# A change to a kernel

A Trainium2 kernel in raw Bass. Each change is traced through the code before it is run; then its result is given, and at the end why.

## The inputs

The reference program's inputs, by name, type and shape:

~~~text
L0_attn_x: float32 [4, 512, 128]
L0_attn_ln_g: float32 [128]
L0_attn_ln_b: float32 [128]
L0_attn_mh_g: float32 [8, 64]
L0_attn_mh_b: float32 [8, 64]
L0_attn_W_up_l: float32 [256, 128]
L0_attn_b_up_l: float32 [256]
L0_attn_W_up_r: float32 [512, 128]
L0_attn_b_up_r: float32 [512]
L0_attn_W_down: float32 [128, 512]
L0_attn_b_down: float32 [128]
L0_attn_conv_w: float32 [4]
L0_attn_conv_b: float32 []
L0_attn_W_skip: float32 [512, 256]
L0_attn_b_skip: float32 [512]
L0_attn_W_i: float32 [8, 256]
L0_attn_b_i: float32 [8]
L0_attn_W_f: float32 [8, 256]
L0_attn_b_f: float32 [8]
L0_attn_W_o: float32 [512, 256]
L0_attn_b_o: float32 [512]
L0_attn_W_q: float32 [512, 256]
L0_attn_b_q: float32 [512]
L0_attn_W_k: float32 [512, 256]
L0_attn_b_k: float32 [512]
L0_attn_W_v: float32 [512, 256]
L0_attn_b_v: float32 [512]
L0_ffn_w_router: float32 [128, 8]
L0_ffn_w1: float32 [8, 128, 512]
L0_ffn_b1: float32 [8, 512]
L0_ffn_w2: float32 [8, 512, 128]
L0_ffn_b2: float32 [8, 128]
~~~

## The kernel

This version passes the check below. Parts that the changes do not touch are left out, as marked.

~~~python
from contextlib import ExitStack
import concourse.bass as bass
from concourse import mybir
F32 = mybir.dt.float32
BF16 = mybir.dt.bfloat16
I32 = mybir.dt.int32
U32 = mybir.dt.uint32
ALU = mybir.AluOpType
ACT = mybir.ActivationFunctionType
AX_X = mybir.AxisListType.X
P = 128
D = 128
NT = 16
NB = 4
NC = 4
S = NC * P
NE = 8
F = 512
FC = F // P
# ... lines 20 to 23 left out
H = 8
HD = 64
HID = H * HD
NP_ = H // 2
CAP = 15.0
NEG = -1.0e30
CONST = {}
# ... lines 31 to 33 left out
    CONST[_n] = (_at, _w)
    _at += _w
NCONST = _at
COL = {"g": 0, "b": 1, "bshift": 2, "bul": 10, "bq": 12, "bk": 16, "bif": 20}
NCOL = 21
# ... lines 39 to 42 left out
        self.eng, self.sem, self.base, self.n = eng, sem, 0, 0
    def did(self, ins):
        ins.then_inc(self.sem, 1)
        self.n += 1
    def do(self, ins):
        self.did(ins)
        self.eng.wait_ge(self.sem, self.base + self.n)
    def settle(self):
        self.eng.wait_ge(self.sem, self.base + self.n)
    def loop(self, i, per):
        self.before = self.base + self.n
# ... lines 54 to 57 left out
def macaron(nc, x, consts, colpack, rowpack, w_router, w1, w2, b2, wul, wult, wurt, wqt, wkt, wskt, wvt, wot,
# ... lines 59 to 63 left out
    with ExitStack() as ctx:
        def sb(name, shape, dt=F32):
            return ctx.enter_context(nc.sbuf_tensor(name, shape, dt))
        def sem(name):
            return ctx.enter_context(nc.semaphore(name))
        bank = [ctx.enter_context(nc.psum_tensor(f"bank{i}", [P, 512], F32)) for i in range(8)]
        X = sb("X", [P, NT, D])
        K = sb("K", [P, NCONST])
        COLS = sb("COLS", [P, NCOL])
        ROWS = sb("ROWS", [P, NROW])
# ... lines 74 to 80 left out
        WURT = sb("WURT", [P, HID])
        WQT = sb("WQT", [P, 2, HID])
        WKT = sb("WKT", [P, 2, HID])
        WSKT = sb("WSKT", [P, 2, HID])
        WVT = sb("WVT", [P, 2, HID])
        WOT = sb("WOT", [P, 2, HID])
        WVF = sb("WVF", [P, HID])
        WOF = sb("WOF", [P, HID])
        WIFT = sb("WIFT", [P, 2, 40])
        WDT = sb("WDT", [P, FC, D])
        HBX = sb("HBX", [P, 2])
        BSH = sb("BSH", [P, 2, 4])
        IDB = sb("IDB", [P, P], BF16)
# ... lines 94 to 100 stand in the diff
            a, w = CONST[name]
            return K[:, a:a + w]
        def row(name, w):
            return ROWS[:, ROW[name]:ROW[name] + w]
        def col(name, i=0, lo=0, hi=P):
            return COLS[lo:hi, COL[name] + i:COL[name] + i + 1]
        ident = const("ident")
# ... lines 108 to 129 left out
        HT = sb("HT", [P, 2, FC, P])
        YB = sb("YB", [P, RING, D])
        QKT = sb("QKT", [P, 8, 512])
        QT, KT = QKT[:, 0:4, :], QKT[:, 4:8, :]
# ... lines 134 to 139 left out
        XT = sb("XT", [P, 512])
        YH = XNT[:, 0:2, :]
        TH = XNT[:, 2:4, :]
        XC = sb("XC", [P, 2, 512])
# ... lines 144 to 146 left out
        GT = sb("GT", [96, 512])
        MM = sb("MM", [H, 512])
        MMID = sb("MMID", [H, 512], BF16)
        M3 = sb("M3", [72, 512], BF16)
        MIN = sb("MIN", [H, NC + 1])
# ... lines 152 to 178 stand in the diff
        fill_made, slots_filled, out_stored = sem("fill_made"), sem("slots_filled"), sem("out_stored")
        dve_step, pool_step = sem("dve_step"), sem("pool_step")
        def per_ffn(name):
            return [sem(f"{name}_{f}") for f in range(2)]
        def per_ffn_ring(name, n=RING):
            return [[sem(f"{name}_{f}_{i}") for i in range(n)] for f in range(2)]
# ... lines 185 to 194 left out
        folds_ready, fold_full, fold_copied = sem("folds_ready"), sem("fold_full"), sem("fold_copied")
        attn_consts = sem("attn_consts")
        a_var, a_rstd, z_ready, u_ready = sem("a_var"), sem("a_rstd"), sem("z_ready"), sem("u_ready")
        a_var2, a_rstd2, ubd_ready = sem("a_var2"), sem("a_rstd2"), sem("ubd_ready")
        pj_full, pj_free = sem("pj_full"), [sem(f"pj_free_{i}") for i in range(2)]
        tr_full, tr_free = sem("tr_full"), sem("tr_free")
# ... lines 201 to 207 stand in the diff
        TR, DM = bank[2], bank[3]
# ... lines 209 to 226 stand in the diff
            return tr_full, tr_at(b, use)
        block = ctx.enter_context(nc.Block())
        def over_blocks(eng, turn):
# ... lines 230 to 278 left out
        def _(pool):
# ... lines 280 to 302 left out
            def norms(b):
                pool.wait_ge(a_var, b + 1)
                g.tensor_tensor(LA[:, 5, :], LA[:, 4, :], MHALF[:, 0:4], ALU.pow).then_inc(a_rstd, 1)
                pool.wait_ge(a_var2, b + 1)
                g.tensor_tensor(LA[:, 8, :], LA[:, 7, :], MHALF[:, 0:4], ALU.pow).then_inc(a_rstd2, 1)
                pool.wait_ge(z_ready, b + 1)
                g.tensor_tensor(UB[:, :, :], UB[:, :, :],
                                row("bdown", D).unsqueeze(1).to_broadcast([P, 4, D]), ALU.add).then_inc(ubd_ready, 1)
            def head_norm(b, c):
# ... lines 312 to 314 left out
                step.do(g.tensor_tensor(H2[:, :, :], H2[:, :, :],
                                        HS[:, 3, :].unsqueeze(2).to_broadcast([P, H, HD]), ALU.mult))
                step.do(g.tensor_tensor(H2[:, :, :], H2[:, :, :],
# ... lines 318 to 324 stand in the diff
                    norms(b + 1)
                for c in range(1, NC):
                    head_norm(b, c)
# ... lines 328 to 337 left out
        def _(act):
# ... lines 339 to 343 left out
            def ffn(f):
# ... lines 345 to 356 left out
                def relu(k, j):
                    act.wait_ge(h_full[f], 2 * k + 1)
                    for c in range(2):
                        ins = a.activation(HT[:, j % 2, c, :], bank[2 + j % 2][:, c * P:(c + 1) * P], ACT.Relu,
                                           bias=W1R[:, j % 2, F + c:F + c + 1])
# ... lines 362 to 371 left out
            def head_in(b):
                act.wait_ge(pj_full, b * NPJ + 1)
                a.activation(XT[:, :], PJ[0][:, :], ACT.Identity, scale=col("g"), bias=col("b")).then_inc(pj_free[0], 1)
            def head_silu(b):
                act.wait_ge(xc_ready, b + 1)
                for j in range(2):
                    act.wait_ge(pj_full, b * NPJ + 2 + j)
                    a.activation(YH[:, j, :], PJ[(1 + j) % 2][:, :], ACT.Identity, scale=0.5,
                                 bias=HBX[:, j:j + 1]).then_inc(pj_free[(1 + j) % 2], 1)
                act.wait_ge(*pj_read_at(b, 1))
                act.wait_ge(*pj_read_at(b, 2))
                a.activation(TH, YH, ACT.Tanh).then_inc(tanh_ready, 1)
            def head_gates(b):
                act.wait_ge(pj_full, b * NPJ + 4)
# ... lines 386 to 461 stand in the diff
            ffn(1)
        @block.tensor
        def _(pe):
            t_ = nc.tensor
            def mm(o, l, r, start=True, stop=True):
                return t_.matmul(o, l, r, start=start, stop=stop, skip_group_check=True)
# ... lines 468 to 535 left out
            def pj_wait(b, u):
                pe.wait_ge(pj_free[u % 2], b * (NPJ // 2) + u // 2 + 1)
                return PJ[u % 2]
            def tr_wait(b, use):
                pe.wait_ge(tr_free, tr_at(b, use))
                return TR
            def head_z(b):
                pe.wait_ge(z_ready, b + 1)
                dst = pj_wait(b, 0)
                for j in range(4):
                    ins = t_.transpose(dst[:, j * P:(j + 1) * P], ZB[:, j, :], ident)
                ins.then_inc(pj_full, 1)
            def head_x(b):
# ... lines 549 to 662 stand in the diff
            ffn(1)
        @block.vector
        def _(dve):
            v = nc.vector
            step = Steps(dve, dve_step)
            do, did = step.do, step.did
            def bc(ap, shape):
                return ap.unsqueeze(len(ap.shape)).to_broadcast(shape)
# ... lines 671 to 782 left out
            def attn_setup():
# ... lines 784 to 790 left out
                did(v.tensor_copy(SEL3[:, :], const("sel")[0:72, :]))
# ... lines 792 to 803 left out
                did(v.tensor_scalar(WKT[:, :, :], WKT[:, :, :], HD ** -0.5, None, ALU.mult))
                did(v.tensor_scalar(COLS[:, COL["bk"]:COL["bk"] + 4], COLS[:, COL["bk"]:COL["bk"] + 4],
                                    HD ** -0.5, None, ALU.mult))
# ... lines 807 to 813 stand in the diff
                    did(v.tensor_tensor(row(name, HID), bank[5 + 2 * i][:, :], row(name, HID), ALU.add))
                rows = ROWS[0:1, 0:4 * HID]
# ... lines 816 to 827 stand in the diff
                dve.wait_ge(attn_consts, 1)
            def norms(b):
                for j in range(4):
# ... lines 831 to 833 left out
                v.tensor_scalar(LA[:, 4, :], LA[:, 3, :], 1e-5, None, ALU.add).then_inc(a_var, 1)
# ... lines 835 to 840 left out
                v.tensor_tensor(UB[:, :, :], UB[:, :, :], bc(LA[:, 5, :], [P, 4, D]), ALU.mult).then_inc(u_ready, 1)
                dve.wait_ge(u_ready, b + 1)
                dve.wait_ge(a_rstd2, b + 1)
                v.tensor_tensor(ZB[:, :, :], UB[:, :, :], bc(LA[:, 8, :], [P, 4, D]), ALU.mult).then_inc(z_ready, 1)
            def add_u(b):
                xs = X[:, bass.ds(b * 4, 4), :]
                dve.wait_ge(ubd_ready, b + 1)
                do(v.tensor_tensor(xs, xs, UB[:, :, :], ALU.add))
            def silu(b):
                dve.wait_ge(tanh_ready, b + 1)
                v.scalar_tensor_tensor(out=XC[:, :, :], in0=TH, scalar=1.0, in1=YH,
                                       op0=ALU.add, op1=ALU.mult).then_inc(xc_ready, 1)
# ... lines 853 to 859 stand in the diff
                do(v.scalar_tensor_tensor(out=GT[0:H, :], in0=TIF[0:H, :], scalar=CAP, in1=FS[:, :],
                                          op0=ALU.mult, op1=ALU.subtract))
                for c in range(NC):
                    at = slice(c * P, (c + 1) * P)
                    do(v.tensor_tensor_scan(MM[:, at], GT[0:H, at], GT[0:H, at], MIN[:, c:c + 1], ALU.max, ALU.max))
# ... lines 865 to 928 stand in the diff
                                          op0=ALU.add, op1=ALU.mult))
                do(v.tensor_reduce(HS[:, 0, :], H2[:, :, :], AX_X, ALU.add))
                do(v.tensor_scalar(HS[:, 0, :], HS[:, 0, :], 1.0 / HD, None, ALU.mult))
                v.tensor_tensor(H2[:, :, :], H2[:, :, :], bc(HS[:, 0, :], [P, H, HD]), ALU.subtract)\
                 .then_inc(cen_ready, 1)
            def variance(b, c):
                dve.wait_ge(sq_ready, b * NC + c + 1)
                do(v.tensor_reduce(HS[:, 1, :], SQ[:, :, :], AX_X, ALU.add))
                v.tensor_scalar(HS[:, 2, :], HS[:, 1, :], 1.0 / HD, 1e-6, ALU.mult, ALU.add).then_inc(hvar_ready, 1)
# ... lines 938 to 995 stand in the diff
            step.looped(NB - 1)
            sequence(NB - 1, True)
            dve.wait_ge(*tr_read_at(NB - 1, "d3"))
            ffn(1)
def _shape_constants(np):
    k = np.zeros((P, NCONST), np.float32)
    def put(name, a):
        at, w = CONST[name]
# ... lines 1004 to 1029 left out
    cols = np.zeros((P, NCOL), np.float32)
# ... lines 1031 to 1039 left out
    rows = np.concatenate([a["b_v"], a["b_o"], a["b_up_r"], a["b_skip"], a["mh_b"].ravel(), a["mh_g"].ravel(),
                           a["b_down"], a["conv_w"], a["conv_b"].reshape(1)])
    gates = np.zeros((P, 2, 40), np.float32)
# ... lines 1043 to 1061 left out
~~~

## The check

Each version is built for the chip and then run in the instruction-level simulator with its race detector on. The run must end, and the outputs must be finite and agree with the reference within bounds. A version can fail by a data race, a semaphore race, a deadlock, NaN or inf, wrong values, a read of memory that it has not written, or a refusal by the build. The simulator fills memory that was never written with NaN and refuses most reads of bytes that still belong to an earlier tile.

## Change 1, to the kernel above

~~~diff
--- before.py
+++ after.py
@@ -94,7 +94,8 @@
         MASKB = sb("MASKB", [P, 512], BF16)
         BULB = sb("BULB", [P, 2, P])
         BIAS3 = sb("BIAS3", [65, 4 * HID], BF16)
-        BMID = sb("BMID", [1, 4 * HID], BF16)
+        SK23 = sb("SK23", [P, 2, HID])
+        BMID = SK23[0:1, :, :].rearrange("p i n -> p (i n)").bitcast(BF16)
         ONES3 = sb("ONES3", [65, P], BF16)
         SEL3 = sb("SEL3", [72, H * P], BF16)
         def const(name):
@@ -152,27 +153,32 @@
         G3 = sb("G3", [H, NC])
         G3M = sb("G3M", [H, NC, NP_])
         AC = sb("AC", [P, NC, H])
-        E12 = sb("E12", [P, NC, 2, H])
+        EW = sb("EW", [P, NC, H])
         DEC = sb("DEC", [P, NC, NP_])
-        KW = sb("KW", [P, H, HD])
-        VX = sb("VX", [P, H, HD + 1])
+        MINM = sb("MINM", [H, NC, NP_])
+        MINB = sb("MINB", [P, NC, NP_])
+        E1 = sb("E1", [P, NP_, P])
+        QS = sb("QS", [P, NP_, P])
+        KW = sb("KW", [P, 2, H, HD])
+        VX = sb("VX", [P, 2, H, HD + 1])
         RTH = sb("RTH", [P, HID])
         xn_flat = XN[:, :, :].rearrange("p t w -> p (t w)")
         OT = xn_flat[:, 0:2 * HID].rearrange("p (i n) -> p i n", i=2)
-        GR = xn_flat[:, 2 * HID:4 * HID].rearrange("p (i n) -> p i n", i=2)
-        SK = HT[:, :, :, :].rearrange("p i c t -> p i (c t)")
+        sel_at = CONST["sel"][0]
+        GR = [xn_flat[:, 2 * HID:3 * HID], xn_flat[:, 3 * HID:4 * HID],
+              K[:, sel_at:sel_at + HID], K[:, sel_at + HID:sel_at + 2 * HID]]
+        SK = [HT[:, i, :, :].rearrange("p c t -> p (c t)") for i in range(2)] + [SK23[:, i, :] for i in range(2)]
         DT = WVT[:, :, :].rearrange("p i (m t) -> p i m t", t=P)
         PT = WOT[:, :, :].rearrange("p i (m t) -> p i m t", t=P)
         w1r_flat = W1R[:, :, :].rearrange("p i n -> p (i n)")
         H2 = w1r_flat[:, 0:HID].rearrange("p (h d) -> p h d", h=H)
         SQ = w1r_flat[:, HID:2 * HID].rearrange("p (h d) -> p h d", h=H)
         CS = sb("CS", [P, NP_, HD + 1])
-        HN = sb("HN", [P, H, HD + 1])
-        DN = sb("DN", [P, 2, H])
+        DN = sb("DN", [P, 2, 2, NP_])
         HS = sb("HS", [P, 4, H])
         OUT = sb("OUT", [P, HID])
         OUTT = sb("OUTT", [P, FC, P])
-        CREDIT = sb("CREDIT", [1, 9])
+        CREDIT = sb("CREDIT", [1, 10])
         x_loaded = [sem(f"x_loaded_{q}") for q in range(4)]
         consts_loaded, cols_loaded = sem("consts_loaded"), sem("cols_loaded")
         ffn_loaded, attn_loaded = sem("ffn_loaded"), sem("attn_loaded")
@@ -201,7 +207,7 @@
         tanh_ready, xc_ready, rows_ready = sem("tanh_ready"), sem("xc_ready"), sem("rows_ready")
         rth_ready, m3_ready = sem("rth_ready"), sem("m3_ready")
         dm_full, decay_ready, st_full, pt_ready = sem("dm_full"), sem("decay_ready"), sem("st_full"), sem("pt_ready")
-        hv_full, hv_read, cs_ready = sem("hv_full"), sem("hv_read"), sem("cs_ready")
+        hv_full, hv_read, cs_ready, qs_ready = sem("hv_full"), sem("hv_read"), sem("cs_ready"), sem("qs_ready")
         cen_ready, sq_ready, hvar_ready = sem("cen_ready"), sem("sq_ready"), sem("hvar_ready")
         hn_ready, outg_ready = sem("hn_ready"), sem("outg_ready")
         PJ = bank[0:2]
@@ -209,18 +215,14 @@
         SB = bank[4:6]
         NB_ = bank[6:8]
         NPJ = 12 + 4 * NC
-        TR_USES = ["g", "k0", "o-1", "d-1", "u0", "k1", "u1", "k2", "o0", "d0", "u2", "k3", "o1", "d1", "o2", "d2"]
+        TR_USES = ["g", "k0", "k1", "u0", "k2", "u1", "o0", "d0", "k3", "u2", "o1", "d1", "o2", "d2", "o3", "d3"]
         NTR = len(TR_USES)
         def pj_use(c, what):
             return 12 + 4 * c + "vors".index(what)
         def pj_read_at(b, u):
             return pj_free[u % 2], b * (NPJ // 2) + u // 2 + 2
         def tr_at(b, use):
-            last = use in ("o3", "d3")
-            n = TR_USES.index(use[0] + "-1" if last else use) + 1
-            if isinstance(b, int) and (use in ("g", "k0") and b == 0 or last and b == NB - 1):
-                return b * NTR + n if b == 0 else (b + 1) * NTR + n - 4
-            return (b + last) * NTR + n - 2
+            return b * NTR + TR_USES.index(use) + 1
         def tr_read_at(b, use):
             return tr_free, tr_at(b, use) + 1
         def tr_full_at(b, use):
@@ -318,7 +320,7 @@
                                         row("mhg", HID).rearrange("p (h d) -> p h d", h=H), ALU.mult))
                 pool.wait_ge(*pj_read_at(b, pj_use(c, "s")))
                 g.tensor_tensor(H2[:, :, :].rearrange("p h d -> p (h d)"), H2[:, :, :].rearrange("p h d -> p (h d)"),
-                                SK[:, c % 2, :], ALU.add).then_inc(hn_ready, 1)
+                                SK[c], ALU.add).then_inc(hn_ready, 1)
             def sequence(b, last):
                 head_norm(b, 0)
                 if not last:
@@ -386,76 +388,101 @@
                 a.activation(TIF[0:H, :], PJ[1][0:H, :], ACT.Tanh, scale=1.0 / CAP, bias=col("bif", 0, 0, H))
                 a.activation(TIF[32:32 + H, :], PJ[1][32:32 + H, :], ACT.Tanh, scale=1.0 / CAP,
                              bias=col("bif", 0, 32, 32 + H)).then_inc(pj_free[1], 1)
-            def head_qk(b):
-                for m in range(8):
-                    act.wait_ge(pj_full, b * NPJ + 5 + m)
-                    a.activation(QKT[:, m, :], PJ[m % 2][:, :], ACT.Identity, bias=col("bq", m))\
-                     .then_inc(pj_free[m % 2], 1)
+            def head_qk(b, m):
+                act.wait_ge(pj_full, b * NPJ + 5 + m)
+                a.activation(QKT[:, m, :], PJ[m % 2][:, :], ACT.Identity, bias=col("bq", m))\
+                 .then_inc(pj_free[m % 2], 1)
+            def head_columns(b):
                 act.wait_ge(*tr_full_at(b, "g"))
-                cols = TR[:, 0:NC * 96].rearrange("p (c q r) -> p c q r", c=NC, q=3)
-                a.activation(AC[:, :, :], cols[:, :, 0, 0:H], ACT.Copy)
-                a.activation(E12[:, :, :, :], cols[:, :, 1:3, 0:H], ACT.Exp)
-                a.activation(DEC[:, :, :], TR[:, 384:384 + NC * NP_].rearrange("p (c m) -> p c m", c=NC), ACT.Exp)\
-                    .then_inc(tr_free, 1)
+                cols = TR[:, 0:NC * 96].rearrange("p (c r) -> p c r", c=NC)
+                per_chunk = TR[:, 384:384 + 2 * NC * NP_].rearrange("p (i c m) -> p i c m", i=2, c=NC)
+                a.activation(AC[:, :, :], cols[:, :, 0:H], ACT.Copy)
+                a.activation(EW[:, :, :], cols[:, :, 64:64 + H], ACT.Exp)
+                a.activation(MINB[:, :, :], per_chunk[:, 1], ACT.Copy)
+                a.activation(DEC[:, :, :], per_chunk[:, 0], ACT.Exp).then_inc(tr_free, 1)
                 act.wait_ge(*tr_read_at(b, "g"))
-            def take(b, c):
-                act.wait_ge(pj_full, b * NPJ + pj_use(c, "v") + 1)
-                a.activation(VX[:, :, 0:HD], PJ[0][:, :].rearrange("p (h d) -> p h d", h=H), ACT.Copy)\
-                    .then_inc(pj_free[0], 1)
-                act.wait_ge(pj_full, b * NPJ + pj_use(c, "o") + 1)
-                a.activation(OT[:, c % 2, :], PJ[1][:, :], ACT.Tanh, scale=0.5).then_inc(pj_free[1], 1)
-                act.wait_ge(pj_full, b * NPJ + pj_use(c, "r") + 1)
-                a.activation(RTH[:, :], PJ[0][:, :], ACT.Tanh, scale=0.5).then_inc(rth_ready, 1)
-                act.wait_ge(pj_full, b * NPJ + pj_use(c, "s") + 1)
-                if not (isinstance(b, int) and b * NC + c == 0):
-                    act.wait_ge(hn_ready, b * NC + c)
-                a.activation(SK[:, c % 2, :], PJ[1][:, :], ACT.Copy).then_inc(pj_free[1], 1)
-            def decays(b, c):
+            def take(b, c, what):
+                u = pj_use(c, what)
+                act.wait_ge(pj_full, b * NPJ + u + 1)
+                if what == "v":
+                    a.activation(VX[:, c % 2, :, 0:HD], PJ[0][:, :].rearrange("p (h d) -> p h d", h=H), ACT.Copy)\
+                        .then_inc(pj_free[0], 1)
+                elif what == "o":
+                    a.activation(OT[:, c % 2, :], PJ[1][:, :], ACT.Tanh, scale=0.5).then_inc(pj_free[1], 1)
+                elif what == "r":
+                    a.activation(RTH[:, :], PJ[0][:, :], ACT.Tanh, scale=0.5).then_inc(rth_ready, 1)
+                else:
+                    a.activation(SK[c], PJ[1][:, :], ACT.Copy).then_inc(pj_free[1], 1)
+            def decays(b, c, hf):
                 n = b * NC + c
                 act.wait_ge(pt_ready, 2 * n + 1)
-                for hf in range(2):
-                    act.wait_ge(dm_full, 2 * n + hf + 1)
-                    for m in range(4):
-                        h = 2 * m + hf
-                        ins = a.activation(DT[:, hf, m, :], DM[:, m * P:(m + 1) * P], ACT.Exp, bias=AC[:, c, h:h + 1])
-                    ins.then_inc(decay_ready, 1)
+                act.wait_ge(dm_full, 3 * n + hf + 1)
+                for m in range(4):
+                    h = 2 * m + hf
+                    ins = a.activation(DT[:, hf, m, :], DM[:, m * P:(m + 1) * P], ACT.Exp, bias=AC[:, c, h:h + 1])
+                ins.then_inc(decay_ready, 1)
+            def state_decays(b, c):
+                n = b * NC + c
+                act.wait_ge(qs_ready, n + 1)
+                act.wait_ge(dm_full, 3 * n + 3)
+                for m in range(4):
+                    ins = a.activation(E1[:, m, :], DM[:, m * P:(m + 1) * P], ACT.Exp, bias=MINB[:, c, m:m + 1])
+                ins.then_inc(decay_ready, 1)
             def squares(b, c):
                 act.wait_ge(cen_ready, b * NC + c + 1)
                 a.activation(SQ[:, :, :], H2[:, :, :], ACT.Square).then_inc(sq_ready, 1)
             def out_t(b, c):
                 act.wait_ge(*tr_full_at(b, f"o{c}"))
                 a.activation(OUTT[:, :, :].rearrange("p m t -> p (m t)"), TR[:, :], ACT.Copy).then_inc(tr_free, 1)
+            def chunk(b, c, last):
+                nxt = (b, c + 1) if c < NC - 1 else None
+                decays(b, c, 0)
+                if c >= 2:
+                    out_t(b, c - 2)
+                if nxt:
+                    take(*nxt, "v")
+                if c:
+                    squares(b, c - 1)
+                decays(b, c, 1)
+                if nxt:
+                    take(*nxt, "o")
+                state_decays(b, c)
+                if nxt:
+                    take(*nxt, "r")
+                    take(*nxt, "s")
+                elif not last:
+                    head_gates(b + 1)
+                if c == 2 and not last:
+                    head_in(b + 1)
+                    head_silu(b + 1)
             def sequence(b, last):
-                decays(b, 0)
-                take(b, 1)
-                decays(b, 1)
-                squares(b, 0)
-                take(b, 2)
-                out_t(b, 0)
-                decays(b, 2)
-                squares(b, 1)
-                take(b, 3)
+                for c in range(NC):
+                    chunk(b, c, last)
                 if not last:
-                    head_in(b + 1)
-                out_t(b, 1)
+                    for m in range(3):
+                        head_qk(b + 1, m)
+                squares(b, 3)
                 if not last:
-                    head_silu(b + 1)
-                decays(b, 3)
-                squares(b, 2)
+                    head_qk(b + 1, 3)
                 out_t(b, 2)
                 if not last:
-                    head_gates(b + 1)
-                squares(b, 3)
+                    for m in range(4, 8):
+                        head_qk(b + 1, m)
+                    take(b + 1, 0, "v")
+                out_t(b, 3)
                 if not last:
-                    head_qk(b + 1)
-                    take(b + 1, 0)
-                out_t(b, 3)
+                    for what in "ors":
+                        take(b + 1, 0, what)
+                    head_columns(b + 1)
             ffn(0)
             head_in(0)
             head_silu(0)
             head_gates(0)
-            head_qk(0)
-            take(0, 0)
+            for m in range(8):
+                head_qk(0, m)
+            for what in "vors":
+                take(0, 0, what)
+            head_columns(0)
             with act.Fori(0, NB - 1) as b:
                 sequence(b, False)
             sequence(NB - 1, True)
@@ -549,114 +576,166 @@
                 pe.wait_ge(*pj_read_at(b, 0))
                 for j in range(2):
                     mm(pj_wait(b, 1 + j)[:, :], WCT[:, j * P:(j + 1) * P], XT[:, :]).then_inc(pj_full, 1)
-            def head_rest(b):
+            def head_gates(b):
                 pe.wait_ge(xc_ready, b + 2)
                 dst = pj_wait(b, 3)
                 for j in range(2):
                     ins = mm(dst[0:40, :], WIFT[:, j, :], XC[:, j, :], j == 0, j == 1)
                 ins.then_inc(pj_full, 1)
-                for w, u0 in ((WQT, 4), (WKT, 8)):
-                    for m in range(4):
-                        dst = pj_wait(b, u0 + m)
-                        for j in range(2):
-                            ins = mm(dst[:, :], w[:, j, m * P:(m + 1) * P], XC[:, j, :], j == 0, j == 1)
-                        ins.then_inc(pj_full, 1)
+            def head_qk(b, w, u0, between=None):
+                for m in range(4):
+                    if m == 1 and between:
+                        between()
+                    dst = pj_wait(b, u0 + m)
+                    for j in range(2):
+                        ins = mm(dst[:, :], w[:, j, m * P:(m + 1) * P], XC[:, j, :], j == 0, j == 1)
+                    ins.then_inc(pj_full, 1)
+            def head_columns(b):
                 pe.wait_ge(rows_ready, b + 1)
                 dst = tr_wait(b, "g")
                 for c in range(NC):
                     t_.transpose(dst[:, c * 96:(c + 1) * 96], GT[:, c * P:(c + 1) * P], ident[0:96, 0:96])
-                mm(dst[:, 384:384 + NC * NP_], const("decl")[0:H, :], G3M[:, :, :].rearrange("p c m -> p (c m)"))\
-                    .then_inc(tr_full, 1)
-            def project(b, c):
-                at = slice(c * P, (c + 1) * P)
+                for i, per_chunk in enumerate((G3M, MINM)):
+                    ins = mm(dst[:, 384 + i * NC * NP_:384 + (i + 1) * NC * NP_], const("decl")[0:H, :],
+                             per_chunk[:, :, :].rearrange("p c m -> p (c m)"))
+                ins.then_inc(tr_full, 1)
+            def k_tokens(b, c):
                 if c == 0:
                     pe.wait_ge(*pj_read_at(b, 10))
                     pe.wait_ge(*pj_read_at(b, 11))
                 dst = tr_wait(b, f"k{c}")
                 for m in range(4):
-                    ins = t_.transpose(dst[:, m * P:(m + 1) * P], KT[:, m, at], ident)
+                    ins = t_.transpose(dst[:, m * P:(m + 1) * P], KT[:, m, c * P:(c + 1) * P], ident)
                 ins.then_inc(tr_full, 1)
-                for i, (what, parts) in enumerate((("v", [(XT[:, at], WVF[:, :])]), ("o", [(XT[:, at], WOF[:, :])]),
-                                                   ("r", [(XT[:, at], WURT[:, :])]),
-                                                   ("s", [(XC[:, j, at], WSKT[:, j, :]) for j in range(2)]))):
-                    dst = pj_wait(b, pj_use(c, what))
-                    mm(dst[:, :], ONES3[:, :], BIAS3[:, i * HID:(i + 1) * HID], True, False)
-                    for x_, w_ in parts:
-                        ins = mm(dst[:, :], x_, w_, False, x_ is parts[-1][0])
-                    ins.then_inc(pj_full, 1)
-            def attend(b, c):
-                n = b * NC + c
+            def project(b, c, what):
                 at = slice(c * P, (c + 1) * P)
-                if c == 0:
-                    pe.wait_ge(m3_ready, b + 1)
-                    pe.wait_ge(*tr_read_at(b, "g"))
+                i = "vors".index(what)
+                parts = {"v": [(XT[:, at], WVF[:, :])], "o": [(XT[:, at], WOF[:, :])], "r": [(XT[:, at], WURT[:, :])],
+                         "s": [(XC[:, j, at], WSKT[:, j, :]) for j in range(2)]}[what]
+                dst = pj_wait(b, pj_use(c, what))
+                mm(dst[:, :], ONES3[:, :], BIAS3[:, i * HID:(i + 1) * HID], True, False)
+                for x_, w_ in parts:
+                    ins = mm(dst[:, :], x_, w_, False, x_ is parts[-1][0])
+                ins.then_inc(pj_full, 1)
+            def decays(b, c, hf):
+                pe.wait_ge(decay_ready, 3 * (b * NC + c) + hf + 1)
+                mm(DM[:, :], IDB[:, :], MASKB[:, :], True, False)
+                for m in range(4):
+                    h = 2 * m + hf
+                    ins = mm(DM[:, m * P:(m + 1) * P], SEL3[:, h * P:(h + 1) * P], M3[:, c * P:(c + 1) * P],
+                             False, m == 3)
+                ins.then_inc(dm_full, 1)
+            def state_decays(b, c):
+                pe.wait_ge(decay_ready, 3 * (b * NC + c) + 3)
+                for m in range(4):
+                    ins = mm(DM[:, m * P:(m + 1) * P], SEL3[:, 2 * m * P + HD:2 * m * P + HD + P],
+                             M3[:, c * P:(c + 1) * P])
+                ins.then_inc(dm_full, 1)
+            def scores(b, c):
                 for hf in range(2):
                     rows = slice(hf * HD, (hf + 1) * HD)
-                    pe.wait_ge(decay_ready, 2 * n + hf + 1)
-                    mm(DM[:, :], IDB[:, :], MASKB[:, :], True, False)
                     for m in range(4):
-                        h = 2 * m + hf
-                        ins = mm(DM[:, m * P:(m + 1) * P], SEL3[:, h * P:(h + 1) * P], M3[:, at], False, m == 3)
-                    ins.then_inc(dm_full, 1)
-                    pe.wait_ge(hv_read, 2 * n + 1)
-                    for m in range(4):
-                        ins = mm(SB[hf][:, m * P:(m + 1) * P], KT[rows, m, at], QT[rows, m, at])
+                        ins = mm(SB[hf][:, m * P:(m + 1) * P], KT[rows, m, c * P:(c + 1) * P],
+                                 QT[rows, m, c * P:(c + 1) * P])
                     ins.then_inc(st_full, 1)
+            def from_state(b, c):
+                n = b * NC + c
                 if c == 0:
                     pe.wait_ge(cs_ready, b + 1)
                 else:
                     pe.wait_ge(*tr_read_at(b, f"u{c - 1}"))
+                pe.wait_ge(hv_read, n + 1)
+                pe.wait_ge(qs_ready, n + 2)
                 for hf in range(2):
                     rows = slice(hf * HD, (hf + 1) * HD)
                     for m in range(4):
-                        mm(NB_[hf][:, m * 65:(m + 1) * 65], QT[rows, m, at], CS[rows, m, :])
+                        mm(NB_[hf][:, m * 65:(m + 1) * 65], QS[rows, m, :], CS[rows, m, :], m == 0, False)
+            def to_state(b, c):
                 pe.wait_ge(*pj_read_at(b, pj_use(c, "v")))
-                if c < NC - 1:
-                    pe.wait_ge(*tr_read_at(b, f"k{c}"))
-                    dst = tr_wait(b, f"u{c}")
-                    for h in range(H):
-                        rows = slice((h % 2) * HD, (h % 2 + 1) * HD)
-                        ins = mm(dst[rows, (h // 2) * 65:(h // 2 + 1) * 65], KW[:, h, :], VX[:, h, :])
-                    ins.then_inc(tr_full, 1)
+                pe.wait_ge(*tr_read_at(b, f"k{c}"))
+                dst = tr_wait(b, f"u{c}")
+                for h in range(H):
+                    rows = slice((h % 2) * HD, (h % 2 + 1) * HD)
+                    ins = mm(dst[rows, (h // 2) * 65:(h // 2 + 1) * 65], KW[:, c % 2, h, :], VX[:, c % 2, h, :])
+                ins.then_inc(tr_full, 1)
+            def values(b, c):
+                pe.wait_ge(*pj_read_at(b, pj_use(c, "v")))
                 for hf in range(2):
-                    pe.wait_ge(pt_ready, 2 * n + hf + 2)
+                    pe.wait_ge(pt_ready, 2 * (b * NC + c) + hf + 2)
                     for m in range(4):
-                        ins = mm(SB[hf][:, m * 65:(m + 1) * 65], PT[:, hf, m, :], VX[:, 2 * m + hf, :])
+                        ins = mm(NB_[hf][:, m * 65:(m + 1) * 65], PT[:, hf, m, :], VX[:, c % 2, 2 * m + hf, :],
+                                 False, True)
                     ins.then_inc(hv_full, 1)
-            def finish(b, c):
+            def transpose_out(b, c):
                 pe.wait_ge(outg_ready, b * NC + c + 2)
                 dst = tr_wait(b, f"o{c}")
                 for m in range(4):
                     ins = t_.transpose(dst[:, m * P:(m + 1) * P], OUT[:, m * P:(m + 1) * P], ident)
                 ins.then_inc(tr_full, 1)
+            def down_out(b, c):
                 dst = tr_wait(b, f"d{c}")
                 for m in range(4):
                     ins = mm(dst[:, 0:D], OUTT[:, m, :], WDT[:, m, :], m == 0, m == 3)
                 ins.then_inc(tr_full, 1)
+            def chunk(b, c, last):
+                more = c < NC - 1
+                if c == 0:
+                    pe.wait_ge(m3_ready, b + 1)
+                decays(b, c, 0)
+                scores(b, c)
+                if c >= 2:
+                    transpose_out(b, c - 2)
+                if more:
+                    project(b, c + 1, "v")
+                decays(b, c, 1)
+                if c >= 2:
+                    down_out(b, c - 2)
+                if more:
+                    project(b, c + 1, "o")
+                    k_tokens(b, c + 1)
+                state_decays(b, c)
+                if more:
+                    project(b, c + 1, "r")
+                    project(b, c + 1, "s")
+                elif not last:
+                    head_gates(b + 1)
+                if c == 2 and not last:
+                    head_z(b + 1)
+                from_state(b, c)
+                if more:
+                    to_state(b, c)
+                if c == 2 and not last:
+                    head_x(b + 1)
+                values(b, c)
             def sequence(b, last):
-                attend(b, 0)
-                project(b, 1)
-                attend(b, 1)
-                project(b, 2)
-                finish(b, 0)
-                attend(b, 2)
-                project(b, 3)
-                if not last:
-                    head_z(b + 1)
-                finish(b, 1)
-                if not last:
-                    head_x(b + 1)
-                attend(b, 3)
-                finish(b, 2)
-                if not last:
-                    head_rest(b + 1)
-                    project(b + 1, 0)
-                finish(b, 3)
+                for c in range(NC):
+                    chunk(b, c, last)
+                if last:
+                    for c in (2, 3):
+                        transpose_out(b, c)
+                        down_out(b, c)
+                    return
+                head_qk(b + 1, WQT, 4)
+                transpose_out(b, 2)
+                head_qk(b + 1, WKT, 8, lambda: down_out(b, 2))
+                project(b + 1, 0, "v")
+                transpose_out(b, 3)
+                project(b + 1, 0, "o")
+                down_out(b, 3)
+                project(b + 1, 0, "r")
+                project(b + 1, 0, "s")
+                head_columns(b + 1)
+                k_tokens(b + 1, 0)
             ffn(0)
             head_z(0)
             head_x(0)
-            head_rest(0)
-            project(0, 0)
+            head_gates(0)
+            head_qk(0, WQT, 4)
+            head_qk(0, WKT, 8)
+            for what in "vors":
+                project(0, 0, what)
+            head_columns(0)
+            k_tokens(0, 0)
             with pe.Fori(0, NB - 1) as b:
                 sequence(b, False)
             sequence(NB - 1, True)
@@ -807,7 +886,7 @@
                 did(v.tensor_scalar(WDT[:, :, :], WDT[:, :, :], 0.5, None, ALU.mult))
                 did(v.tensor_scalar(col("bif"), col("bif"), 1.0 / CAP, None, ALU.mult))
                 did(v.tensor_tensor(row("bsk", HID), row("bsk", HID), row("mhb", HID), ALU.add))
-                did(v.memset(VX[:, :, :], 1.0))
+                did(v.memset(VX[:, :, :, :], 1.0))
                 did(v.memset(GT[:, :], 0.0))
                 for i, name in enumerate(("bv", "bo")):
                     dve.wait_ge(fold_full, 2 * i + 2)
@@ -816,12 +895,12 @@
                 step.settle()
                 do(v.tensor_copy(BIAS3[0:1, :], rows))
                 do(v.tensor_tensor(rows, rows, BIAS3[0:1, :], ALU.subtract))
-                do(v.tensor_copy(BMID[:, :], rows))
-                did(v.tensor_copy(BIAS3[32:33, :], BMID[:, :]))
-                do(v.tensor_tensor(rows, rows, BMID[:, :], ALU.subtract))
+                do(v.tensor_copy(BMID, rows))
+                did(v.tensor_copy(BIAS3[32:33, :], BMID))
+                do(v.tensor_tensor(rows, rows, BMID, ALU.subtract))
                 did(v.tensor_copy(BIAS3[64:65, :], rows))
                 for i, s in enumerate((*pj_free, tr_free, xc_ready, pt_ready, decay_ready, hv_read,
-                                       outg_ready, hn_ready)):
+                                       outg_ready, hn_ready, qs_ready)):
                     v.memset(CREDIT[:, i:i + 1], 0.0).then_inc(s, 1)
                 step.settle()
                 v.memset(MIN[:, :], 0.0).then_inc(attn_consts, 1)
@@ -853,7 +932,7 @@
             def reset_state():
                 did(v.memset(CS[:, :, 0:HD], 0.0))
                 v.memset(CS[:, :, HD:HD + 1], 1.0).then_inc(cs_ready, 1)
-            def gates(b):
+            def gate_scans(b):
                 dve.wait_ge(*pj_read_at(b, 3))
                 do(v.tensor_scalar(F15[:, :], TIF[32:32 + H, :], CAP, None, ALU.mult))
                 do(v.tensor_tensor_scan(FS[:, :], const("reset")[0:H, :], F15[:, :], 0.0, ALU.mult, ALU.add))
@@ -865,64 +944,64 @@
                     if c < NC - 1:
                         last = slice((c + 1) * P - 1, (c + 1) * P)
                         do(v.tensor_tensor(MIN[:, c + 1:c + 2], FS[:, last], MM[:, last], ALU.add))
+            def gate_rows(b):
                 m4 = MM[:, :].rearrange("p (c t) -> p c t", c=NC)
                 a4 = GT[0:H, :].rearrange("p (c t) -> p c t", c=NC)
-                did(v.tensor_tensor(GT[32:32 + H, :].rearrange("p (c t) -> p c t", c=NC),
-                                    bc(MIN[:, 0:NC], [H, NC, P]), m4, ALU.subtract))
                 did(v.tensor_tensor(GT[64:64 + H, :].rearrange("p (c t) -> p c t", c=NC), a4,
                                     bc(m4[:, :, P - 1], [H, NC, P]), ALU.subtract))
                 do(v.tensor_tensor(G3[:, :], MIN[:, 0:NC], m4[:, :, P - 1], ALU.subtract))
-                v.tensor_tensor(G3M[:, :, :], bc(G3[:, :], [H, NC, NP_]),
-                                const("decr")[0:H, :].unsqueeze(1).to_broadcast([H, NC, NP_]), ALU.mult)\
-                    .then_inc(rows_ready, 1)
+                heads = const("decr")[0:H, :].unsqueeze(1).to_broadcast([H, NC, NP_])
+                did(v.tensor_tensor(G3M[:, :, :], bc(G3[:, :], [H, NC, NP_]), heads, ALU.mult))
+                do(v.tensor_tensor(MINM[:, :, :], bc(MIN[:, 0:NC], [H, NC, NP_]), heads, ALU.mult))
+                v.memset(CREDIT[:, 0:1], 0.0).then_inc(rows_ready, 1)
                 do(v.tensor_copy(M3[0:H, :], MM[:, :]))
                 do(v.tensor_tensor(MM[:, :], MM[:, :], M3[0:H, :], ALU.subtract))
                 do(v.tensor_copy(MMID[:, :], MM[:, :]))
                 did(v.tensor_copy(M3[32:32 + H, :], MMID[:, :]))
                 do(v.tensor_tensor(MM[:, :], MM[:, :], MMID[:, :], ALU.subtract))
                 v.tensor_copy(M3[64:64 + H, :], MM[:, :]).then_inc(m3_ready, 1)
-            def take(b, c):
+            def take_k(b, c):
                 if c == 0:
                     dve.wait_ge(*tr_read_at(b, "g"))
                 dve.wait_ge(*tr_full_at(b, f"k{c}"))
-                v.tensor_tensor(KW[:, :, :], TR[:, :].rearrange("p (h d) -> p h d", h=H),
-                                bc(E12[:, c, 1, :], [P, H, HD]), ALU.mult).then_inc(tr_free, 1)
+                v.tensor_tensor(KW[:, c % 2, :, :], TR[:, :].rearrange("p (h d) -> p h d", h=H),
+                                bc(EW[:, c, :], [P, H, HD]), ALU.mult).then_inc(tr_free, 1)
+            def take_r(b, c):
                 dve.wait_ge(rth_ready, b * NC + c + 1)
-                if not (isinstance(b, int) and b * NC + c == 0):
-                    dve.wait_ge(outg_ready, b * NC + c)
-                v.scalar_tensor_tensor(out=GR[:, c % 2, :], in0=RTH[:, :], scalar=1.0, in1=PJ[0][:, :],
+                v.scalar_tensor_tensor(out=GR[c], in0=RTH[:, :], scalar=1.0, in1=PJ[0][:, :],
                                        op0=ALU.add, op1=ALU.mult).then_inc(pj_free[0], 1)
-            def weigh(b, c):
+            def weigh(b, c, hf):
                 n = b * NC + c
-                for hf in range(2):
-                    dve.wait_ge(st_full, 2 * n + hf + 1)
-                    dve.wait_ge(decay_ready, 2 * n + hf + 2)
-                    v.tensor_tensor(PT[:, hf, :, :].rearrange("p m t -> p (m t)"), SB[hf][:, :],
-                                    DT[:, hf, :, :].rearrange("p m t -> p (m t)"), ALU.mult).then_inc(pt_ready, 1)
-            def collect(b, c):
+                dve.wait_ge(st_full, 2 * n + hf + 1)
+                dve.wait_ge(decay_ready, 3 * n + hf + 2)
+                v.tensor_tensor(PT[:, hf, :, :].rearrange("p m t -> p (m t)"), SB[hf][:, :],
+                                DT[:, hf, :, :].rearrange("p m t -> p (m t)"), ALU.mult).then_inc(pt_ready, 1)
+            def scale_q(b, c):
                 n = b * NC + c
-                hn = HN[:, :, :].rearrange("p (m two) d -> p two m d", two=2)
-                e1 = E12[:, c, 0, :].rearrange("p (m two) -> p two m", two=2)
+                dve.wait_ge(decay_ready, 3 * n + 4)
+                v.tensor_tensor(QS[:, :, :], QT[:, :, c * P:(c + 1) * P], E1[:, :, :], ALU.mult).then_inc(qs_ready, 1)
+            def new_state(b, c):
+                dve.wait_ge(*tr_full_at(b, f"u{c}"))
+                if c == 0:
+                    dve.wait_ge(cs_ready, b + 1)
+                do(v.tensor_tensor(CS[:, :, :], CS[:, :, :], bc(DEC[:, c, :], [P, NP_, HD + 1]), ALU.mult))
+                v.tensor_tensor(CS[:, :, :], CS[:, :, :], TR[:, 0:260].rearrange("p (m d) -> p m d", m=4),
+                                ALU.add).then_inc(tr_free, 1)
+                dve.wait_ge(*tr_read_at(b, f"u{c}"))
+            def centre(b, c):
+                n = b * NC + c
+                sums = [NB_[hf][:, 0:260].rearrange("p (m d) -> p m d", m=4) for hf in range(2)]
+                h2 = H2[:, :, :].rearrange("p (m two) d -> p two m d", two=2)
                 for hf in range(2):
                     dve.wait_ge(hv_full, 2 * n + hf + 1)
-                    do(v.tensor_tensor(hn[:, hf], NB_[hf][:, 0:260].rearrange("p (m d) -> p m d", m=4),
-                                       bc(e1[:, hf], [P, 4, HD + 1]), ALU.mult))
-                    v.tensor_tensor(hn[:, hf], hn[:, hf], SB[hf][:, 0:260].rearrange("p (m d) -> p m d", m=4),
-                                    ALU.add).then_inc(hv_read, 1)
-                if c < NC - 1:
-                    dve.wait_ge(*tr_full_at(b, f"u{c}"))
-                    if c == 0:
-                        dve.wait_ge(cs_ready, b + 1)
-                    do(v.tensor_tensor(CS[:, :, :], CS[:, :, :], bc(DEC[:, c, :], [P, NP_, HD + 1]), ALU.mult))
-                    v.tensor_tensor(CS[:, :, :], CS[:, :, :], TR[:, 0:260].rearrange("p (m d) -> p m d", m=4),
-                                    ALU.add).then_inc(tr_free, 1)
-                    dve.wait_ge(*tr_read_at(b, f"u{c}"))
-            def centre(b, c):
-                n = b * NC + c
-                dve.wait_ge(hv_read, 2 * n + 3)
-                do(v.tensor_scalar(DN[:, 0, :], HN[:, :, HD], 1.0, 2.0, ALU.max, ALU.mult))
-                do(v.reciprocal(DN[:, 1, :], DN[:, 0, :]))
-                do(v.tensor_tensor(H2[:, :, :], HN[:, :, 0:HD], bc(DN[:, 1, :], [P, H, HD]), ALU.mult))
+                    did(v.tensor_scalar(DN[:, 0, hf, :], sums[hf][:, :, HD], 1.0, 2.0, ALU.max, ALU.mult))
+                step.settle()
+                do(v.reciprocal(DN[:, 1, :, :], DN[:, 0, :, :]))
+                did(v.tensor_tensor(h2[:, 0], sums[0][:, :, 0:HD], bc(DN[:, 1, 0, :], [P, NP_, HD]), ALU.mult))
+                step.settle()
+                v.tensor_tensor(h2[:, 1], sums[1][:, :, 0:HD], bc(DN[:, 1, 1, :], [P, NP_, HD]), ALU.mult)\
+                 .then_inc(hv_read, 1)
+                dve.wait_ge(hv_read, n + 2)
                 dve.wait_ge(*pj_read_at(b, pj_use(c, "o")))
                 flat = H2[:, :, :].rearrange("p h d -> p (h d)")
                 do(v.scalar_tensor_tensor(out=flat, in0=OT[:, c % 2, :], scalar=1.0, in1=flat,
@@ -938,58 +1017,61 @@
             def gate(b, c):
                 dve.wait_ge(hn_ready, b * NC + c + 2)
                 dve.wait_ge(*pj_read_at(b, pj_use(c, "r")))
-                v.tensor_tensor(OUT[:, :], H2[:, :, :].rearrange("p h d -> p (h d)"), GR[:, c % 2, :], ALU.mult)\
+                if c:
+                    dve.wait_ge(*tr_full_at(b, f"o{c - 1}"))
+                v.tensor_tensor(OUT[:, :], H2[:, :, :].rearrange("p h d -> p (h d)"), GR[c], ALU.mult)\
                  .then_inc(outg_ready, 1)
             def update_x(b, c):
                 dve.wait_ge(*tr_full_at(b, f"d{c}"))
                 t = X[:, bass.ds(b * 4 + c, 1), :].rearrange("p a d -> p (a d)")
                 v.tensor_tensor(t, t, TR[:, 0:D], ALU.add).then_inc(tr_free, 1)
+            def chunk(b, c, last):
+                more = c < NC - 1
+                weigh(b, c, 0)
+                if c:
+                    variance(b, c - 1)
+                if c >= 2:
+                    update_x(b, c - 2)
+                if more:
+                    take_k(b, c + 1)
+                weigh(b, c, 1)
+                scale_q(b, c)
+                if more:
+                    take_r(b, c + 1)
+                    new_state(b, c)
+                if c:
+                    gate(b, c - 1)
+                if c == 2 and not last:
+                    silu(b + 1)
+                centre(b, c)
+                if c == 1 and not last:
+                    norms(b + 1)
             def sequence(b, last):
-                weigh(b, 0)
-                collect(b, 0)
-                take(b, 1)
-                centre(b, 0)
-                weigh(b, 1)
-                variance(b, 0)
-                collect(b, 1)
-                gate(b, 0)
-                take(b, 2)
-                if not last:
-                    norms(b + 1)
-                centre(b, 1)
-                update_x(b, 0)
-                weigh(b, 2)
-                variance(b, 1)
-                collect(b, 2)
-                gate(b, 1)
-                take(b, 3)
-                if not last:
-                    add_u(b + 1)
-                centre(b, 2)
-                update_x(b, 1)
-                weigh(b, 3)
-                variance(b, 2)
-                collect(b, 3)
+                for c in range(NC):
+                    if c == 3 and not last:
+                        add_u(b + 1)
+                    chunk(b, c, last)
                 if not last:
                     reset_state()
-                    silu(b + 1)
-                gate(b, 2)
-                centre(b, 3)
+                    gate_scans(b + 1)
+                variance(b, 3)
                 update_x(b, 2)
                 if not last:
-                    gates(b + 1)
-                variance(b, 3)
-                if not last:
-                    take(b + 1, 0)
+                    gate_rows(b + 1)
                 gate(b, 3)
                 update_x(b, 3)
+                if not last:
+                    take_k(b + 1, 0)
+                    take_r(b + 1, 0)
             ffn(0)
             add_u(0)
             reset_state()
             silu(0)
-            gates(0)
-            take(0, 0)
-            PER = 72
+            gate_scans(0)
+            gate_rows(0)
+            take_k(0, 0)
+            take_r(0, 0)
+            PER = 69
             with dve.Fori(0, NB - 1) as b:
                 step.loop(b, PER)
                 sequence(b, False)
~~~

### Trace

1. The hunks in order.
- BMID becomes a BF16 view of new SK23.
- E12 and HN go. EW, MINM, MINB, E1, QS arrive. KW and VX double. GR and SK become four slots each, two GR slots inside const "sel". DN is reshaped, CREDIT grows to 10.
- Semaphore qs_ready is added.
- TR_USES is reordered and tr_at simplified.
- Pool reads `SK[c]`.
- ACT: head_qk per m, head_columns, take split, state_decays, chunk order.
- PE: state_decays through DM, from_state and values both into NB_, new order.
- DVE setup: VX memset, BMID, one more credit.
- DVE: gate_scans/gate_rows, take_k/take_r, scale_q, new_state, centre on PSUM, PER 72 to 69.

2. Aliases. SK23 on one partition is 2*512 fp32, or 2048 BF16, which is 4*HID. BMID is read only in setup, before attn_consts; ACT first writes SK23 in `take(b, 2, "s")`, behind pj_full, which is behind the credits. SEL3 is `[72, H * P]` copied from `const("sel")[0:72, :]`, so sel is 1024 wide, exactly two HID slots. The copy is settled in setup, before DVE's `take_r(0, 2)` overwrites it. No other printed line reads sel; the left-out lines are not guessed at.

3. Credits. `(*pj_free, tr_free, xc_ready, pt_ready, decay_ready, hv_read, outg_ready, hn_ready, qs_ready)` is 2+8 = 10 columns, matching CREDIT.

4. PER. gates loses one `did` (GT rows 32) and gains G3M and MINM: +1. collect's two `do` per chunk go: -8. The CS `do` stays three. centre went from 6 counted steps to 7 (two DN, reciprocal, h2[0], flat, reduce, scale): +4. 72+1-8+4 = 69, which agrees.

5. TR order. PE issues g, k0; chunk 0: k1, u0; chunk 1: k2, u1; chunk 2: o0, d0, k3, u2; chunk 3: o1, d1; then o2, d2, o3, d3. This equals TR_USES. With one credit, g of block 0 waits for 1, and use n waits for all earlier reads.

6. PJ order. Uses 0 to 27 are issued in order: z and conv of b+1 in chunk 2 after s3 (27), gates in chunk 3, then q, k, and chunk 0's v o r s. Does head_z in chunk 2 block DVE? It needs r3 read; `take_r(b, 3)` precedes `new_state(b, 2)` on DVE, and its rth_ready comes from ACT after state_decays(2), whose dm_full is already issued. No cycle. z_ready comes from `norms(b + 1)` at the end of DVE chunk 1, and pool reaches its norms after head_norm(b,0), which needs only variance(b,0) from DVE chunk 1.

7. Deadlock at chunk 2. DVE's update_x(0) needs d0; PE's down_out(0) needs out_t(0), which ACT runs before take v. ACT's squares(1) needs centre(1), already done. PE's k3 needs update_x(0), which DVE runs before take_k(3). gate(1) needs o0, issued early. silu(b+1) needs ACT's head_silu, which needs head_x; PE reaches it after to_state(2), without needing silu or centre(2). This closes.

8. Deadlock at the block end. PE: q0..q3, o2, k0, d2, k1..k3, v, o3, o, d3, r, s, g, k tokens. ACT: qk0..2, squares(3), qk3, out_t(2), qk4..7, v, out_t(3), o, r, s, columns. q3 (use 7) needs use 5 read, done by ACT m=1. k0 (use 8) needs use 6, ACT m=2, before squares. d2 needs out_t(2). o3 needs gate(3), reached on DVE after gate_scans (ACT head_gates, chunk 3), variance(3), update_x(2) and gate_rows. g needs update_x(3). No cycle. The last block drops the b+1 parts on every engine consistently.

9. DM and decay_ready. PE waits `3 * (b * NC + c) + hf + 1`; with the credit, n=0 gives 1, 2, 3, and n=5 gives 16, 17, 18, each meaning every earlier DM use has been read. ACT waits dm_full 3n+1, 3n+2, 3n+3. weigh waits 3n+2 and 3n+3, scale_q 3n+4. DT reuse: pt_ready 2n+1. E1 reuse: qs_ready n+1. All count correctly.

10. scores lost its hv_read wait. Can it overwrite SB while weigh(n-1) reads? PE's own values(n-1) waited `pt_ready` 2(n-1)+3, meaning both weighs had completed. Closed. Values no longer writes SB.

11. NB_ accumulation. from_state uses `m == 0, False`: the first clears the bank's bits and m=1..3 find them clear and overwrite; values then adds with start False. The Trainium skill's PSUM page allows exactly this, one first_mm per bank and quadrant with groups on disjoint columns; all outputs cover 128 partitions. The two row tiles go to different banks, so that page's row-tile warning is not met. centre reads NB_[0] after hv_full 2n+1, while PE can write only NB_[1]; the next from_state waits `hv_read, n + 1`, incremented by the last NB_ reader after a settle of the other readers.

12. State scaling. `2 * m * P + HD` for 128 columns takes 64 columns of head 2m, then 64 of 2m+1, ending at 960 of 1024. It matches QT's partition split. With sel carrying the same -M that decays relied on, E1 = exp(MIN - M), with MINB spread by decl and decr as DEC's was. This replaces E12's first half, and scaling Q also scales the normaliser column. The four starts into DM only clear bits; the data stays.

13. Columns. GT rows 32..39 stay zero from the memset; EW reads 64..71. 384+32 = 416 columns fit the bank. rows_ready follows `do(MINM)`, which waits for the GT rows, G3M and MINM. MINB is written and read on ACT; `act.wait_ge(*tr_read_at(b, "g"))` stands between.

14. Reuse of slots.
- VX/KW parity: writes for c+1 follow a PE result issued after values(c-1).
- OT: take o(c+1) follows ACT's squares(c-1), after centre(c-1) read it.
- GR[c]: gate(b-1,c) is earlier on DVE, and DVE waits in between for counted steps issued after it.
- SK[c]: a block apart, ordered through hn_ready, outg_ready and o3.
- QS: centre(n-1) waited for hv_full, after from_state.
- QT/KT: head_qk(b+1) matmuls follow values(b,3), and from_state waited for qs_ready.
- XC/XT: head_z is issued after s3.
- OUT: gate waits for o{c-1}; c=0 has d3 waited before it.
- M3, CS: rewritten after centre(3).

15. Operands. centre's multiplies take one PSUM input each; all new fp32 operands start at partition 0 except GT's output at 64. Growth is E1, QS, half of KW and VX, less HN and E12: about 6 KiB. The total cannot be formed because allocations are left out. H remains a residual risk.

16. Weighing. No wait is short by one, no cycle appears, and PER agrees. The riskiest new access is centre reading the two-stage sum in NB_ while PE moves to the next chunk; `pe.wait_ge(hv_read, n + 1)` closes it. The forecast is a pass, with unseen space and the bitcast as the remaining doubts.

Verdict before the run: it passes the check (chance of passing: 85 in 100).

### Result

The version passed the check.

## Why change 1 passed

A near version deadlocked:

~~~text
DeadlockException: Deadlock detected!
simulate(): machine quiescent with 26 timeline(s) still parked — deadlock:
  core 0 I-1121: parked on SemWait { wait: SyncWait { sync_type: semaphore, id: 197, ant_name: Some("tr_full"), wait_mode: sem_ge_reg, wait_value: None, wait_reg: Some("Activation_tmp_1118") }, receive_overhead_ns: 8 }
  core 0 I-148: parked on SemWait { wait: SyncWait { sync_type: semaphore, id: 136, ant_name: Some("scattered_1"), wait_mode: sem_ge_imm, wait_value: Some(256), wait_reg: None }, receive_overhead_ns: 0 }
[cut]
~~~

From that version to this one (the hunks that bear on the fault; 17 others are left out):

~~~diff
--- before.py
+++ after.py
@@ -468,9 +469,10 @@
                     for m in range(4, 8):
                         head_qk(b + 1, m)
+                    take(b + 1, 0, "v")
                 out_t(b, 3)
                 if not last:
+                    for what in "ors":
+                        take(b + 1, 0, what)
                     head_columns(b + 1)
-                    for what in "vors":
-                        take(b + 1, 0, what)
             ffn(0)
             head_in(0)
@@ -646,5 +650,5 @@
                     rows = slice(hf * HD, (hf + 1) * HD)
                     for m in range(4):
-                        mm(NB_[hf][:, m * 65:(m + 1) * 65], QS[rows, m, :], CS[rows, m, :], True, False)
+                        mm(NB_[hf][:, m * 65:(m + 1) * 65], QS[rows, m, :], CS[rows, m, :], m == 0, False)
             def to_state(b, c):
                 pe.wait_ge(*pj_read_at(b, pj_use(c, "v")))
@@ -699,22 +708,23 @@
                     head_x(b + 1)
                 values(b, c)
-                if c in (1, 2):
-                    finish(b, c - 1)
             def sequence(b, last):
                 for c in range(NC):
                     chunk(b, c, last)
-                if not last:
-                    head_qk(b + 1, WQT, 4)
-                finish(b, 2)
-                if not last:
-                    head_qk(b + 1, WKT, 8)
-                finish(b, 3)
-                if not last:
-                    first_chunk(b + 1)
-            def first_chunk(b):
-                head_columns(b)
-                k_tokens(b, 0)
-                for what in "vors":
-                    project(b, 0, what)
+                if last:
+                    for c in (2, 3):
+                        transpose_out(b, c)
+                        down_out(b, c)
+                    return
+                head_qk(b + 1, WQT, 4)
+                transpose_out(b, 2)
+                head_qk(b + 1, WKT, 8, lambda: down_out(b, 2))
+                project(b + 1, 0, "v")
+                transpose_out(b, 3)
+                project(b + 1, 0, "o")
+                down_out(b, 3)
+                project(b + 1, 0, "r")
+                project(b + 1, 0, "s")
+                head_columns(b + 1)
+                k_tokens(b + 1, 0)
             ffn(0)
             head_z(0)
@@ -1040,17 +1054,20 @@
                 if not last:
                     reset_state()
-                    gates(b + 1)
+                    gate_scans(b + 1)
                 variance(b, 3)
                 update_x(b, 2)
+                if not last:
+                    gate_rows(b + 1)
                 gate(b, 3)
+                update_x(b, 3)
                 if not last:
                     take_k(b + 1, 0)
                     take_r(b + 1, 0)
-                update_x(b, 3)
             ffn(0)
             add_u(0)
             reset_state()
             silu(0)
-            gates(0)
+            gate_scans(0)
+            gate_rows(0)
             take_k(0, 0)
             take_r(0, 0)
~~~

Uses of TR run one at a time: `tr_wait` for use n needs every earlier use read. At a block's end PE issues o3, d3, then g and k0 of the next block. So g waits for the read of d3, which is DVE's `update_x(b, 3)`. In this version that call stands before `take_k(b + 1, 0)`, and d3 itself needs `update_x(b, 2)`, `gate(b, 3)` and `out_t(b, 3)`, all reached earlier.

The near version put `update_x(b, 3)` after `take_k(b + 1, 0)` and `take_r(b + 1, 0)`. There `take_k` with c == 0 waits for `tr_read_at(b, "g")`. ACT gives that read in `head_columns`, after waiting for g on tr_full. PE cannot issue g until d3 is read, and DVE cannot read d3 until `take_k` passes: a cycle. The message shows an Activation register wait on "tr_full", likely that `head_columns` wait in the first loop trip. The "scattered_1" wait is likely downstream. The prologue has no earlier d3, so it got through. The rule comes from the code.

A second fault stood behind it (no run shown isolates it): `True, False` on every m in `from_state` clears the bank's written bits four times, so `values` would overwrite columns of m = 0 to 2. `m == 0, False` prevents this, by the Trainium skill's PSUM page.

On a chip. No chip run of this version is shown, and a pass in the simulator leaves that open.

The trace in hindsight. Step 8 decided it: it lists "g needs update_x(3)" and finds no cycle, though it does not quote that `update_x(b, 3)` precedes `take_k(b + 1, 0)`. Step 11 closes the written-bits risk. The recount agrees: 10 credits, PER 72+1-8+4 = 69, 28 PJ uses per block, growth 6144 bytes plus 4 for CREDIT.

Step 15 is false in "all new fp32 operands start at partition 0 except GT's output at 64": `QS[rows, m, :]` starts at 64 when hf is 1, as `CS[rows, m, :]` does, so both matmul operands match.

Step 12 rested on the left-out contents of sel, decl and decr. The pass settles those for the simulator, and also the space and bitcast doubts of steps 15 and 16.

To carry over. When several engines share one PSUM bank through a counted order of uses, check at the block boundary that each engine reads the last use of the old block before it waits for a use of the next one. Where several column groups of one bank and quadrant accumulate later, check that only the first matmul there sets start.
